# A change to a kernel

A Trainium2 kernel in raw Bass. Each change is traced through the code before it is run; then its result is given, and at the end why.

## The inputs

The reference program's inputs, by name, type and shape:

~~~text
L0_attn_x: float32 [16, 256, 128]
L0_attn_W: float32 [128, 384]
L0_attn_b: float32 [384]
L0_ffn_gamma_light: float32 [128]
L0_ffn_wq_light: float32 [128, 512]
L0_ffn_wkv_light: float32 [128, 1024]
L0_ffn_wo_light: float32 [512, 128]
L0_ffn_q_routing_token: float32 [128]
L0_ffn_kv_routing_token: float32 [128]
L0_ffn_gamma_heavy: float32 [128]
L0_ffn_wq_heavy: float32 [128, 512]
L0_ffn_wkv_heavy: float32 [1024, 128]
L0_ffn_wo_heavy: float32 [512, 128]
L0_c: float32 [16, 128]
L0_wmod: float32 [128, 768]
~~~

## The kernel

This version passes the check below. Parts that the changes do not touch are left out, as marked.

~~~python
from contextlib import ExitStack
import numpy as np
import concourse.bass as bass
from concourse import mybir
from concourse.alu_op_type import AluOpType as ALU
ACT = mybir.ActivationFunctionType
AX = mybir.AxisListType
F32 = mybir.dt.float32
F32R = mybir.dt.float32r
P = 128
B, N, D = 16, 256, 128
C = N // P
HEADS, DH = 8, 64
HID = HEADS * DH
NQ = 128
# ... lines 16 to 21 left out
PAIRS = B // 2
def at_least(eng, sem, value):
# ... lines 24 to 49 stand in the diff
        def sb(name, shape, dt=F32):
            return ctx.enter_context(nc.sbuf_tensor(name, shape, dt))
        def sem(name):
            return ctx.enter_context(nc.semaphore(name))
        ps = [ctx.enter_context(nc.psum_tensor(f"bank{i}", [P, 512], F32)) for i in range(8)]
        xh_dram = nc.dram_tensor("xh_scratch", [B, P, C * D], F32).ap()
        mod_rows_dram = nc.dram_tensor("mod_rows_scratch", [B, 4, D], F32).ap()
        X = sb("X", [P, B, C, D])
        XT_hi = sb("XT_hi", [P, B, N], F32R)
        XT_lo = sb("XT_lo", [P, B, N], F32R)
        ident = sb("ident", [P, P])
        tri = sb("tri", [P, P])
        ones = sb("ones", [P, P])
# ... lines 63 to 65 left out
        mod_bc = sb("mod_bc", [P, B, 4, D])
# ... lines 67 to 76 left out
        wo_l_sb = sb("wo_l_sb", [P, 4, D])
        wo_h_sb = sb("wo_h_sb", [P, 4, D])
        U_w = [sb(f"U_w_{s}", [P, HEADS, D], F32R) for s in ("hi", "lo")]
# ... lines 80 to 82 left out
        S_all = sb("S_all", [P, B, C, 2])
        two = range(2)
        xhs = [sb(f"xhs{i}", [P, C, D]) for i in two]
        R = 2 * B
        S_dense = sb("S_dense", [P, C, R])
        s_rows = sb("s_rows", [R, N])
        smax = sb("smax", [R, 1])
# ... lines 90 to 100 left out
        wsel = sb("wsel", [R, 2, N])
        selT = sb("selT", [P, 2, C, R])
        pos_p = sb("pos_p", [P, C, B])
        pos = sb("pos", [P, C, B])
# ... lines 105 to 111 left out
        late = sb
        sb = lambda name, shape, dt=F32: early.enter_context(nc.sbuf_tensor(name, shape, dt))
# ... lines 114 to 133 left out
        hT = [sb(f"hT{i}", [P, N]) for i in two]
# ... lines 135 to 137 left out
        sm = [sb(f"sm{i}", [P, 3 * P]) for i in two]
# ... lines 139 to 144 left out
        ao = [sb(f"ao{i}", [P, C, D]) for i in two]
# ... lines 146 to 158 left out
        s4 = [sb(f"s4{i}", [P, 4]) for i in two]
# ... lines 160 to 175 stand in the diff
        rt = [sb(f"rt{i}", [P, D]) for i in two]
        ob = [sb(f"ob{i}", [P, C, D]) for i in two]
        x_in = [sem(f"x_in{i}") for i in range(4)]
        c_in, wmod_in, w_at_in, wl_in, wh_in, wo_in = (sem("c_in"), sem("wmod_in"), sem("w_at_in"), sem("wl_in"),
# ... lines 180 to 187 left out
        w_small, w_ps, w_tr, w_prod, v_scaled, w_hi, w_split = (
            sem("w_small"), sem("w_ps"), sem("w_tr"), sem("w_prod"), sem("v_scaled"), sem("w_hi"), sem("w_split"))
# ... lines 190 to 196 left out
        lt = {n: sem("l_" + n) for n in (
            "xt0", "xt1", "up", "vp", "hi", "lo", "v", "Sp", "mx", "p", "ri", "pn", "PTp", "PT", "Op", "oT", "outp", "fin", "x")}
        hv = {n: sem("h_" + n) for n in (
            "xt0", "xt1", "G", "xqp", "xq", "gtp", "gt", "tp", "thi", "tlo", "vp", "v", "Sp", "mx", "p", "ri", "pn",
            "PTp", "PT", "Op", "oT", "outp", "rt", "scp", "fin", "ob", "out0", "out1")}
# ... lines 202 to 207 stand in the diff
        TRANSPOSED = (0, 1, 4)
# ... lines 209 to 213 left out
        def _(sp):
# ... lines 215 to 222 left out
            sp.wait_ge(fix_done, 3)
            sp.dma_start(mod_rows_dram, mod_fix[:, :, :]).then_inc(mod_out, 16)
            sp.wait_ge(mod_out, 16)
# ... lines 226 to 254 stand in the diff
            def store(p, k):
                b = 2 * p + k
                sp.wait_ge(hv["ob"], b + 1)
                sp.dma_start(out[b].rearrange("(c p) d -> p c d", p=P), ob[k][:, :, :]).then_inc(hv[f"out{k}"], 16)
            for p in range(2):
                for k in range(2):
# ... lines 261 to 268 stand in the diff
            for k in range(2):
                sp.wait_ge(hv[f"out{k}"], 16 * PAIRS)
        @block.gpsimd
        def _(pool):
# ... lines 273 to 301 left out
            def modulate(p, k):
# ... lines 303 to 311 left out
                pool.tensor_tensor(h2[k][:, :, :], hm[k][:, :, :],
                                   mod_bc[:, b, 2:3, :].broadcast_to([P, C, D]), ALU.add).then_inc(a["h2"], 1)
            def rms(p, k):
# ... lines 315 to 322 stand in the diff
                q = pr[k % 4][:, :].rearrange("p (h t) -> p h t", h=4)
                pool.tensor_tensor(q, q, rinv[k % 4][:, :, None].broadcast_to([P, 4, P]), ALU.mult)\
                    .then_inc(lt["pn"], 1)
            def add_light(p, k):
                if k % 2 == 0:
                    return
# ... lines 329 to 335 stand in the diff
                q = pr[k % 4][:, :].rearrange("p (h t) -> p h t", h=2)
                pool.tensor_tensor(q, q, rinv[k % 4][:, 0:2, None].broadcast_to([P, 2, N]), ALU.mult)\
                    .then_inc(hv["pn"], 1)
            def add_heavy(p, k):
# ... lines 340 to 342 left out
                pool.wait_ge(hv["fin"], 2 * b + 2)
# ... lines 344 to 350 stand in the diff
            act.dma_start(c_sb[:, :], c).then_inc(c_in, 16)
# ... lines 352 to 418 left out
            def squares(p, k):
# ... lines 420 to 426 left out
            def xt_hi(p, k):
# ... lines 428 to 436 stand in the diff
                act.activation(cd_e[:, :], cd_t[:, :], ACT.Exp, accum_out=cd_sum[:, :]).then_inc(r["e"], 1)
                act.wait_ge(r["e"], n + 1)
                act.activation(cd_ln[:, :], cd_sum[:, :], ACT.Ln).then_inc(r["ln"], 1)
# ... lines 440 to 446 stand in the diff
                if w < 0:
# ... lines 448 to 454 stand in the diff
                act.wait_ge(lt["Op"], g + 1)
                at_least(act, lt["outp"], 2 * b + w - 1)
                act.activation(oT[w][:, 2 * half:2 * half + 2, :],
                               ps[6][:, 0:2 * P].rearrange("p (q t) -> p q t", q=2), ACT.Copy).then_inc(lt["oT"], 1)
            def exps(p, k):
# ... lines 460 to 466 left out
            def cd_act(p, k):
                u = 8 * p + k
                if not isinstance(p, int) or CD_FIRST <= u < CD_FIRST + CD_ITERS:
                    cd_sums(u - CD_FIRST)
# ... lines 471 to 489 stand in the diff
                act.wait_ge(hv["tp"], g + 1)
                act.activation(U[b_par(k)][0][:, 2 * j:2 * j + 2, 0:NQ],
                               ps[0][:, 0:2 * NQ].rearrange("p (h t) -> p h t", h=2), ACT.Copy).then_inc(hv["thi"], 1)
# ... lines 493 to 498 stand in the diff
                                   bias=nmx[k % 4][:, i:i + 1],
                                   accum_out=sums[k % 4][:, i:i + 1]).then_inc(hv["p"], 1)
            def rt_evac(p, k):
                if k % 4 != 3:
# ... lines 503 to 518 stand in the diff
                pe.matmul(out, weights[1], moving[0], start=start, stop=False)
                pe.matmul(out, weights[0], moving[1], start=False, stop=False)
                return pe.matmul(out, weights[0], moving[0], start=False, stop=stop)
# ... lines 522 to 532 left out
            def w_piece(p, k):
                n = 2 * p + k
                if not isinstance(n, int) or n >= len(W_PIECES):
                    return
                if n == 0:
                    pe.wait_ge(col_sb, 2)
                    pe.wait_ge(wl_in, 32)
                else:
                    pe.wait_ge(*evacuated(n - 1))
                if n == 4:
                    pe.wait_ge(wh_in, 80)
                what, light = W_PIECES[n].split()[0], "light" in W_PIECES[n]
                for q in range(4):
                    o = ps[7][:, q * P:(q + 1) * P]
                    if what == "wv":
                        mm = pe.transpose(o, wv_hT[:, q, :], ident[:, :])
                    elif what in ("wq", "wk"):
                        src = wkv_raw[:, 0:HID] if what == "wk" else wq_raw[:, 0 if light else 1, :]
                        mm = pe.transpose(o, src[:, q * P:(q + 1) * P], ident[:, :])
                    else:
                        r0 = DH * (what == "odd")
                        if light:
                            mm = pe.matmul(o, wkT[r0:r0 + DH, q, :], wqT[r0:r0 + DH, 0, q, :], start=True, stop=True)
                        else:
                            mm = pe.matmul(o, wqT[r0:r0 + DH, 1, q, :], wk_hT[r0:r0 + DH, q, :], start=True, stop=True)
                mm.then_inc(w_ps, 1)
# ... lines 559 to 600 left out
            def x_transpose(p, k):
                b = 2 * p + k
                pe.wait_ge(a["xh"], 2 * b + 2)
                at_least(pe, a["xlo"], b)
# ... lines 605 to 629 stand in the diff
                b, w, par = 2 * p + k // 4, k % 4 - 2, b_par(k)
                if w < 0:
                    return
                if w == 0:
                    pe.wait_ge(lt["lo"], 4 * b + 2)
# ... lines 635 to 646 stand in the diff
                       [u[:, 4 * half:4 * half + 4, w * P:(w + 1) * P] for u in U[par]]).then_inc(lt["Sp"], 1)
# ... lines 648 to 653 stand in the diff
                mm.then_inc(lt["PTp"], 1)
            def values(p, k):
                g, b, j, par = 8 * p + k, 2 * p + k // 4, k % 4, b_par(k)
# ... lines 657 to 662 stand in the diff
# ... lines 663 to 667 left out
            def out_light(p, k):
                if k % 2 == 0:
# ... lines 670 to 719 stand in the diff
                                   start=True, stop=True)
                mm.then_inc(hv["tp"], 1)
            def project_vh(p, k):
# ... lines 723 to 734 stand in the diff
                                (XT_hi[:, b, :], XT_lo[:, b, :]))
                mm.then_inc(hv["Sp"], 1)
# ... lines 737 to 742 stand in the diff
                mm.then_inc(hv["PTp"], 1)
            def values_h(p, k):
# ... lines 745 to 750 stand in the diff
                        h = 2 * j + i
                        mm = pe.matmul(ps[6][i * DH:(i + 1) * DH, 0:NQ], V[par][:, w, h * DH:(h + 1) * DH],
# ... lines 753 to 755 left out
            def out_heavy(p, k):
                if k % 4 != 3:
                    return
                g, b, par = 8 * p + k, 2 * p + k // 4, b_par(k)
                pe.wait_ge(hv["oT"], g + 1)
                pe.wait_ge(hv["xq"], min(b + 4, B) if isinstance(b, int) else b + 4)
                if isinstance(b, int) and b + 4 > B:
# ... lines 763 to 769 stand in the diff
                    return
# ... lines 771 to 781 stand in the diff
                (me, ce), (mo, co) = (st[..., 1], st[..., 2]), (st[..., 4], st[..., 5])
                dve.tensor_tensor(t[0], me, mo, ALU.add).then_inc(three, 1)
# ... lines 784 to 850 left out
            def w_prods(p, k):
                n = 2 * p + k - 1
                if not isinstance(n, int) or not 0 <= n <= len(W_PIECES):
                    return
                if n == 4:
                    dve.wait_ge(w_prod, 2)
                    dve.tensor_copy(U_w[0][:, :, :], big[:, :, :]).then_inc(w_hi, 1)
                    dve.wait_ge(w_hi, 2)
                    dve.tensor_tensor(U_w[1][:, :, :], big[:, :, :], U_w[0][:, :, :].bitcast(F32), ALU.subtract)\
                        .then_inc(w_split, 1)
                elif n == 8:
                    dve.wait_ge(w_prod, 5)
                    dve.tensor_copy(VH_w[0][:, :], v_big[:, 1, :]).then_inc(w_hi, 1)
                    dve.wait_ge(w_hi, 3)
                    dve.tensor_tensor(VH_w[1][:, :], v_big[:, 1, :], VH_w[0][:, :].bitcast(F32), ALU.subtract)\
                        .then_inc(w_split, 1)
                elif n not in TRANSPOSED:
                    dve.wait_ge(w_ps, n + 1)
                    if n == 7:
                        dve.tensor_scalar(v_big[:, 1, :], ps[7][:, :], gam_col[:, 1:2], None, ALU.mult).then_inc(w_prod, 1)
                    else:
                        dst, j = (big, 0) if n < 4 else (T_w, 1)
                        i = int("odd" in W_PIECES[n])
                        dve.scalar_tensor_tensor(dst[:, i:HEADS:2, :], ps[7][:, :].rearrange("p (h d) -> p h d", h=4),
                                                 gam_sc[:, j:j + 1], gam_bc[:, j:j + 1, :].broadcast_to([P, 4, D]),
                                                 ALU.mult, ALU.mult).then_inc(w_prod, 1)
            def v_evac(p, k):
# ... lines 878 to 880 left out
                dve.tensor_tensor(va[k][:, :, :], ps[3][:, 0:N].rearrange("p (c d) -> p c d", c=C),
                                  bv_bc[:, None, :].broadcast_to([P, C, D]), ALU.add).then_inc(a["v"], 1)
            def scores_ready(p, k):
# ... lines 884 to 890 stand in the diff
            def mask_max(p, k):
# ... lines 892 to 894 left out
            def neg_max_a(p, k):
# ... lines 896 to 899 left out
            def attn_out(p, k):
# ... lines 901 to 942 left out
                dve.tensor_copy(S_all[:, b, :, :], s4[k][:, :].rearrange("p (c t) -> p c t", c=C)).then_inc(a["S"], 1)
            def xhat(p, k):
# ... lines 945 to 951 left out
            def xt_lo(p, k):
                b = 2 * p + k
# ... lines 954 to 973 stand in the diff
                dve.wait_ge(r["na"], n)
                dve.tensor_tensor(cd_m[:, :], smax[:, :], cd_na[:, :], ALU.min).then_inc(r["m"], 1)
                dve.wait_ge(r["m"], n + 1)
                dve.tensor_scalar(cd_t[:, :], s_rows[:, :], cd_na[:, :], cd_m[:, :], ALU.min, ALU.subtract)\
                    .then_inc(r["t"], 1)
# ... lines 979 to 985 stand in the diff
                dve.wait_ge(lt["Sp"], g + 1)
                dve.tensor_reduce(nmx[k % 4][:, :], ps[2 + k % 2][:, :].rearrange("p (h t) -> p h t", h=4), AX.X,
                                  ALU.max, negate=True).then_inc(lt["mx"], 1)
            def recip(p, k):
                g = 8 * p + k
# ... lines 991 to 996 stand in the diff
                dve.tensor_copy(pt[k % 2][:, :], ps[4 + k % 2][:, :]).then_inc(lt["PT"], 1)
            def finish_light(p, k):
                if k % 2 == 0:
                    return
# ... lines 1001 to 1007 stand in the diff
# ... lines 1008 to 1011 left out
            def cd_dve(p, k):
# ... lines 1013 to 1015 left out
                elif u == CD_FIRST + CD_ITERS:
                    dve.wait_ge(r["ln"], CD_ITERS)
                    dve.tensor_scalar(cd_na[:, :], cd_ln[:, :], cd_m[:, :], log_k[:, :], ALU.add, ALU.subtract)\
# ... lines 1019 to 1051 stand in the diff
                        .then_inc(hv["G"], 1)
            def t_lo(p, k):
                g, b, j, par = 8 * p + k, 2 * p + k // 4, k % 4, b_par(k)
# ... lines 1055 to 1058 left out
            def v_evac_h(p, k):
                b, w, par = 2 * p + k // 4, k % 4 // 2, b_par(k)
# ... lines 1061 to 1068 stand in the diff
                dve.wait_ge(hv["Sp"], g + 1)
                dve.tensor_reduce(nmx[k % 4][:, 0:2], ps[2 + k % 2][:, :].rearrange("p (h t) -> p h t", h=2), AX.X,
                                  ALU.max, negate=True).then_inc(hv["mx"], 1)
            def recip_h(p, k):
                g = 8 * p + k
                dve.wait_ge(hv["p"], 2 * g + 2)
                dve.reciprocal(rinv[k % 4][:, 0:2], sums[k % 4][:, 0:2]).then_inc(hv["ri"], 1)
# ... lines 1076 to 1081 stand in the diff
                if k % 4 != 3:
# ... lines 1083 to 1096 stand in the diff
def kernel(**inputs):
# ... lines 1098 to 1111 left out
~~~

## The check

Each version is built for the chip and then run in the instruction-level simulator with its race detector on. The run must end, and the outputs must be finite and agree with the reference within bounds. A version can fail by a data race, a semaphore race, a deadlock, NaN or inf, wrong values, a read of memory that it has not written, or a refusal by the build. The simulator fills memory that was never written with NaN and refuses most reads of bytes that still belong to an earlier tile.

## Change 1, to the kernel above

~~~diff
--- before.py
+++ after.py
@@ -24,26 +24,47 @@
     if isinstance(value, int) and value <= 0:
         return
     eng.wait_ge(sem, value)
-def run_stages(eng, stages, units, first, last, extra=None):
-    def step(p, k):
+UNITS_A, UNITS_LH = 2, 8
+LOOP_A, LOOP_L, LOOP_H = (5, PAIRS), (3, PAIRS - 1), (3, PAIRS)
+L_AT = UNITS_A * PAIRS
+L_AT_END = L_AT + 7
+SELECTION = UNITS_LH * PAIRS
+H_AT = SELECTION + 3
+H_AT_END = SELECTION + 10
+H_END = UNITS_LH * PAIRS + 13
+def steps(phase, units, first, end):
+    stages, extra = phase
+    for t in range(first, end):
         for lag, f in stages:
-            q, kk = p + (k - lag) // units, (k - lag) % units
-            if isinstance(p, int) and not 0 <= q < PAIRS:
-                continue
-            f(q, kk)
+            if 0 <= t - lag < units * PAIRS:
+                f(*divmod(t - lag, units))
         if extra is not None:
-            extra(p, k)
-    deepest = max(lag for lag, _ in stages)
-    tail = -(-deepest // units)
-    for p in range(first):
+            extra(*divmod(t, units))
+def loop(eng, phase, units, pairs):
+    stages, extra = phase
+    with eng.Fori(*pairs) as p:
         for k in range(units):
-            step(p, k)
-    with eng.Fori(first, last) as p:
-        for k in range(units):
-            step(p, k)
-    for p in range(last, PAIRS + tail):
-        for k in range(units):
-            step(p, k)
+            for lag, f in stages:
+                f(p + (k - lag) // units, (k - lag) % units)
+            if extra is not None:
+                extra(p, k)
+def run_phases(eng, phase_a, phase_l, phase_h):
+    steps(phase_a, UNITS_A, 0, UNITS_A * LOOP_A[0])
+    loop(eng, phase_a, UNITS_A, LOOP_A)
+    for t in range(L_AT, L_AT_END):
+        steps(phase_a, UNITS_A, t, t + 1)
+        steps(phase_l, UNITS_LH, t - L_AT, t - L_AT + 1)
+    steps(phase_l, UNITS_LH, L_AT_END - L_AT, UNITS_LH * LOOP_L[0])
+    loop(eng, phase_l, UNITS_LH, LOOP_L)
+    steps(phase_l, UNITS_LH, UNITS_LH * LOOP_L[1], H_AT)
+    for t in range(H_AT, H_AT_END):
+        steps(phase_h, UNITS_LH, t - H_AT, t - H_AT + 1)
+        steps(phase_l, UNITS_LH, t, t + 1)
+    steps(phase_h, UNITS_LH, H_AT_END - H_AT, UNITS_LH * LOOP_H[0])
+    loop(eng, phase_h, UNITS_LH, LOOP_H)
+    steps(phase_h, UNITS_LH, UNITS_LH * LOOP_H[1], H_END)
+def is_unit(g, *units):
+    return isinstance(g, int) and g in units
 def adaln_routed_attention(nc, x, w_attn, b_attn, gamma_l, wq_l, wkv_l, wo_l, q_tok, kv_tok,
                            gamma_h, wq_h, wkv_h, wo_h, c, wmod, out):
     with ExitStack() as ctx:
@@ -160,16 +181,16 @@
         early.close()
         sb = late
         xt = [[sb(f"xt{i}{s}", [P, N], F32R) for s in ("hi", "lo")] for i in two]
-        xh = [sb(f"xh{i}", [P, C, D]) for i in two]
         U = [[sb(f"U{i}{s}", [P, HEADS, N], F32R) for s in ("hi", "lo")] for i in two]
         V = [sb(f"V{i}", [P, C, HID]) for i in two]
+        pr = [sb(f"pr{i}", [P, 512]) for i in range(4)]
         nmx = [sb(f"nmx{i}", [P, 4]) for i in range(4)]
         sums = [sb(f"sums{i}", [P, 4]) for i in range(4)]
         rinv = [sb(f"rinv{i}", [P, 4]) for i in range(4)]
-        pr = [sb(f"pr{i}", [P, 512]) for i in range(4)]
         pt = [sb(f"pt{i}", [P, 512]) for i in two]
         oT = [sb(f"oT{i}", [P, 4, P]) for i in two]
         tmp = [sb(f"tmp{i}", [P, C, D]) for i in two]
+        xh = [sb(f"xh{i}", [P, C, D]) for i in two]
         G = [sb(f"G{i}", [P, C, NQ]) for i in two]
         GT = [sb(f"GT{i}", [P, C, P]) for i in two]
         xq = [sb(f"xq{i}", [P, NQ]) for i in two]
@@ -202,6 +223,8 @@
         block = ctx.enter_context(nc.Block())
         CD_FIRST = 8 * (PAIRS - 1) - CD_ITERS
         TOP_FIRST = CD_FIRST + CD_ITERS + 2
+        ROWS_AT = B + 4
+        OUT_LAG = 8
         def b_par(k):
             return k // 4
         W_PIECES = ("wq light", "wk light", "even light", "odd light", "wq heavy", "even heavy", "odd heavy", "wv heavy")
@@ -226,29 +249,36 @@
             sp.dma_start(mod_bc[:, :, :, :].rearrange("p b j d -> p (b j d)"),
                          mod_rows_dram.rearrange("b j d -> (b j d)").rearrange("(a n) -> a n", a=1)
                          .broadcast_to([P, B * 4 * D])).then_inc(mod_in, 16)
-            with sp.Fori(0, PAIRS) as p:
-                for k in range(2):
-                    sp.wait_ge(a["xh"], 4 * p + 2 * k + 2)
-                    sp.dma_start(xh_dram[2 * p + k], xhs[k][:, :, :].rearrange("p c d -> p (c d)")).then_inc(a[f"xhd{k}"], 16)
-            sp.wait_ge(a["xlo"], B)
-            sp.wait_ge(w_split, 3)
+            def keep_rows(p, k):
+                sp.wait_ge(a["xh"], 4 * p + 2 * k + 2)
+                sp.dma_start(xh_dram[2 * p + k], xhs[k][:, :, :].rearrange("p c d -> p (c d)")).then_inc(a[f"xhd{k}"], 16)
             def load_light(p, k):
                 b = 2 * p + k
                 at_least(sp, lt["Sp"], 4 * (b - 1))
                 sp.dma_start(xt[k][0][:, :].bitcast(F32), XT_hi[:, b, :].bitcast(F32)).then_inc(lt[f"xt{k}"], 16)
                 sp.dma_start(xt[k][1][:, :].bitcast(F32), XT_lo[:, b, :].bitcast(F32)).then_inc(lt[f"xt{k}"], 16)
+            with sp.Fori(0, PAIRS - 2) as p:
+                for k in range(2):
+                    keep_rows(p, k)
+            sp.wait_ge(w_split, 3)
+            sp.wait_ge(a["xlo"], 2)
             for k in range(2):
                 load_light(0, k)
+            for p in range(PAIRS - 2, PAIRS):
+                for k in range(2):
+                    keep_rows(p, k)
+            sp.wait_ge(a["xlo"], B)
             with sp.Fori(1, PAIRS) as p:
                 for k in range(2):
                     load_light(p, k)
-            sp.wait_ge(lt["Sp"], 4 * B)
             for k in range(2):
                 sp.wait_ge(a[f"xhd{k}"], 16 * PAIRS)
             def load_heavy(p, k):
                 b = 2 * p + k
                 at_least(sp, hv["vp"], 2 * (b - 1))
                 at_least(sp, hv["xqp"], b - 1)
+                if is_unit(b, 0, 1):
+                    sp.wait_ge(lt["Sp"], 4 * (B - 1 + b))
                 sp.dma_start(xt[k][0][:, :].bitcast(F32), XT_hi[:, b, :].bitcast(F32)).then_inc(hv[f"xt{k}"], 16)
                 sp.dma_start(xt[k][1][:, :].bitcast(F32), XT_lo[:, b, :].bitcast(F32)).then_inc(hv[f"xt{k}"], 16)
                 sp.dma_start(xh[k][:, :, :].rearrange("p c d -> p (c d)"), xh_dram[b]).then_inc(hv[f"xt{k}"], 16)
@@ -261,8 +291,8 @@
                     load_heavy(p, k)
             with sp.Fori(2, PAIRS) as p:
                 for k in range(2):
+                    load_heavy(p, k)
                     store(p - 2, k)
-                    load_heavy(p, k)
             for p in range(PAIRS - 2, PAIRS):
                 for k in range(2):
                     store(p, k)
@@ -315,8 +345,6 @@
                 pool.wait_ge(a["ssc"], 2 * p + k + 1)
                 at_least(pool, a["xh"], 2 * (2 * p + k - 1))
                 pool.tensor_tensor(rn[k][:, :], ssc[k][:, :], neg_half[:, 0:C], ALU.pow).then_inc(a["rn"], 1)
-            run_stages(pool, [(4, residual), (5, modulate), (4, ln2_rstd), (6, rms)], 2, 5, PAIRS)
-            pool.wait_ge(a["xlo"], B)
             def normalise(p, k):
                 g = 8 * p + k
                 pool.wait_ge(lt["ri"], g + 1)
@@ -329,7 +357,6 @@
                 b, w = 2 * p + k // 4, k % 4 // 2
                 pool.wait_ge(lt["fin"], 2 * b + w + 1)
                 pool.tensor_tensor(X[:, b, w, :], X[:, b, w, :], tmp[w][:, 0, :], ALU.add).then_inc(lt["x"], 1)
-            run_stages(pool, [(5, normalise), (9, add_light)], 8, 3, PAIRS)
             def normalise_h(p, k):
                 g = 8 * p + k
                 pool.wait_ge(hv["ri"], g + 1)
@@ -344,7 +371,9 @@
                 at_least(pool, hv[f"out{b_par(k)}"], 16 * p)
                 pool.tensor_tensor(ob[b_par(k)][:, :, :], X[:, b], tmp[b_par(k)][:, :, :], ALU.add)\
                     .then_inc(hv["ob"], 1)
-            run_stages(pool, [(3, normalise_h), (11, add_heavy)], 8, 3, PAIRS)
+            run_phases(pool, ([(4, residual), (5, modulate), (4, ln2_rstd), (6, rms)], None),
+                       ([(5, normalise), (9, add_light)], None),
+                       ([(3, normalise_h), (11, add_heavy)], None))
         @block.scalar
         def _(act):
             act.preload_act_table_set("natural_log_exp_and_others")
@@ -428,9 +457,6 @@
                 b = 2 * p + k
                 act.wait_ge(a["xp"], b + 1)
                 act.activation(XT_hi[:, b, :], ps[1][:, 0:N], ACT.Copy).then_inc(a["xhi"], 1)
-            run_stages(act, [(2, qk_evac), (1, h_evac), (6, squares), (3, exps_a), (5, ln2), (0, ln1), (3, pt_evac_a),
-                             (7, xt_hi)], 2, 5, PAIRS, extra=w_evac)
-            act.wait_ge(a["xlo"], B)
             def cd_sums(n):
                 act.wait_ge(r["t"], n + 1)
                 at_least(act, r["ln"], n)
@@ -440,7 +466,7 @@
             def u_hi(p, k):
                 b, j = 2 * p + k // 4, k % 4
                 act.wait_ge(lt["up"], 4 * b + j + 1)
-                act.activation(U[b_par(k)][0][:, 2 * j:2 * j + 2, :], ps[j == 1][:, :].rearrange("p (h t) -> p h t", h=2),
+                act.activation(U[b_par(k)][0][:, 2 * j:2 * j + 2, :], ps[7 * (j == 1)][:, :].rearrange("p (h t) -> p h t", h=2),
                                ACT.Copy).then_inc(lt["hi"], 1)
             def v_evac_l(p, k):
                 b, w = 2 * p + k // 4, k % 4 - 2
@@ -448,7 +474,7 @@
                     return
                 act.wait_ge(lt["vp"], 2 * b + w + 1)
                 at_least(act, lt["Op"], 4 * (b - 2) + 2 * (w + 1))
-                act.activation(V[b_par(k)][:, w, :], ps[1][:, :], ACT.Copy).then_inc(lt["v"], 1)
+                act.activation(V[b_par(k)][:, w, :], ps[7][:, :], ACT.Copy).then_inc(lt["v"], 1)
             def o_evac(p, k):
                 g, b, j = 8 * p + k, 2 * p + k // 4, k % 4
                 w, half = j // 2, j % 2
@@ -471,19 +497,26 @@
                 elif u == CD_FIRST + CD_ITERS + 1:
                     act.wait_ge(r["tf"], 1)
                     act.activation(score[:, :], cd_t[:, :], ACT.Exp).then_inc(r["sc"], 1)
-            run_stages(act, [(7, o_evac), (1, v_evac_l), (0, u_hi), (0, cd_act), (3, exps)], 8, 3, PAIRS - 1)
+            def pt_evac_act(p, k):
+                if not is_unit(p, PAIRS - 1):
+                    return
+                g = 8 * p + k
+                act.wait_ge(lt["PTp"], g + 1)
+                act.wait_ge(lt["Op"], g - 1)
+                act.wait_ge(lt["PT"], g)
+                act.activation(pt[k % 2][:, :], ps[4 + k % 2][:, :], ACT.Copy).then_inc(lt["PT"], 1)
             def xq_evac(p, k):
                 if k % 4:
                     return
                 b = 2 * p + k // 4
                 act.wait_ge(hv["xqp"], b + 1)
-                act.activation(xq[b_par(k)][:, :], ps[7][:, 0:NQ], ACT.Copy).then_inc(hv["xq"], 1)
+                act.activation(xq[b_par(k)][:, :], ps[1][:, 0:NQ], ACT.Copy).then_inc(hv["xq"], 1)
             def gt_evac(p, k):
                 if k % 4:
                     return
                 b = 2 * p + k // 4
                 act.wait_ge(hv["gtp"], b + 1)
-                act.activation(GT[b_par(k)][:, :, :], ps[7][:, P:3 * P].rearrange("p (c t) -> p c t", c=C),
+                act.activation(GT[b_par(k)][:, :, :], ps[1][:, P:3 * P].rearrange("p (c t) -> p c t", c=C),
                                ACT.Copy).then_inc(hv["gt"], 1)
             def t_hi(p, k):
                 g, j = 8 * p + k, k % 4
@@ -493,6 +526,8 @@
             def exps_h(p, k):
                 g = 8 * p + k
                 act.wait_ge(hv["mx"], g + 1)
+                if is_unit(g, 0, 1, 2, 3):
+                    act.wait_ge(lt["PTp"], 8 * PAIRS - 3 + g)
                 at_least(act, hv["PTp"], g - 3)
                 for i in range(2):
                     act.activation(pr[k % 4][:, i * N:(i + 1) * N], ps[2 + k % 2][:, i * N:(i + 1) * N], ACT.Exp,
@@ -503,16 +538,18 @@
                     return
                 b = 2 * p + k // 4
                 act.wait_ge(hv["outp"], b + 1)
-                act.activation(rt[b_par(k)][:, :], ps[7][:, 0:D], ACT.Copy).then_inc(hv["rt"], 1)
+                act.activation(rt[b_par(k)][:, :], ps[1][:, 0:D], ACT.Copy).then_inc(hv["rt"], 1)
             def pt_evac_h(p, k):
                 g = 8 * p + k
                 act.wait_ge(hv["PTp"], g + 1)
+                if is_unit(g, 0):
+                    act.wait_ge(lt["Op"], 8 * PAIRS)
                 at_least(act, hv["Op"], g - 1)
                 act.activation(pt[k % 2][:, :], ps[4 + k % 2][:, :], ACT.Copy).then_inc(hv["PT"], 1)
-            act.wait_ge(lt["Op"], 8 * PAIRS)
-            act.wait_ge(lt["PT"], 8 * PAIRS)
-            run_stages(act, [(0, xq_evac), (10, rt_evac), (5, pt_evac_h), (0, t_hi), (7, gt_evac), (2, exps_h)],
-                       8, 3, PAIRS)
+            run_phases(act, ([(2, qk_evac), (1, h_evac), (6, squares), (3, exps_a), (5, ln2), (0, ln1), (3, pt_evac_a),
+                              (7, xt_hi)], w_evac),
+                       ([(7, o_evac), (1, v_evac_l), (0, u_hi), (6, pt_evac_act), (0, cd_act), (3, exps)], None),
+                       ([(0, xq_evac), (10, rt_evac), (5, pt_evac_h), (0, t_hi), (7, gt_evac), (2, exps_h)], None))
         @block.tensor
         def _(pe):
             def triple(out, weights, moving, start=True, stop=True):
@@ -605,25 +642,29 @@
                 for i in range(C):
                     mm = pe.transpose(ps[1][:, i * P:(i + 1) * P], xhs[k][:, i, :], ident[:, :])
                 mm.then_inc(a["xp"], 1)
-            run_stages(pe, [(0, h_transpose), (2, value_a), (3, values_a), (1, scores_a), (0, query_key), (6, x_transpose),
-                            (2, p_transpose_a)], 2, 5, PAIRS, extra=w_piece)
-            pe.wait_ge(r["Sd"], 2)
-            for i in range(C):
-                mm = pe.transpose(ps[7][0:R, i * P:(i + 1) * P], S_dense[:, i, :], ident[:, :])
-            mm.then_inc(r["Sp"], 1)
-            pe.wait_ge(r["rows"], 1)
-            pe.wait_ge(a["xlo"], B)
-            pe.wait_ge(a["ao"], 2 * B)
-            pe.wait_ge(w_split, 3)
-            pe.wait_ge(wo_in, 32)
+            def score_rows(p, k):
+                pe.wait_ge(r["Sd"], 2)
+                pe.wait_ge(a["ao"], 2 * B)
+                for i in range(C):
+                    mm = pe.transpose(ps[6][0:R, i * P:(i + 1) * P], S_dense[:, i, :], ident[:, :])
+                mm.then_inc(r["Sp"], 1)
+            def extra_a(p, k):
+                w_piece(p, k)
+                if is_unit(2 * p + k, ROWS_AT + 1):
+                    score_rows(p, k)
             def project(p, k):
                 b, j = 2 * p + k // 4, k % 4
+                if is_unit(j, 0) and is_unit(b, 0, 1, 2):
+                    pe.wait_ge(a["xlo"], b + 1 if b < 2 else B)
+                if is_unit(b, 0) and j == 0:
+                    pe.wait_ge(a["hT"], B)
+                    pe.wait_ge(w_split, 3)
                 if j == 1:
                     at_least(pe, lt["v"], 2 * b)
                 else:
                     at_least(pe, lt["lo"], 4 * b + (0, None, 1, 3)[j])
                 for i in range(2):
-                    mm = triple(ps[j == 1][:, i * N:(i + 1) * N], [u[:, 2 * j + i, :] for u in U_w],
+                    mm = triple(ps[7 * (j == 1)][:, i * N:(i + 1) * N], [u[:, 2 * j + i, :] for u in U_w],
                                 (XT_hi[:, b, :], XT_lo[:, b, :]))
                 mm.then_inc(lt["up"], 1)
             def project_v(p, k):
@@ -635,12 +676,16 @@
                 else:
                     pe.wait_ge(lt["v"], 2 * b + 1)
                 pe.wait_ge(lt[f"xt{par}"], 32 * (p + 1))
-                triple(ps[1][:, :], [t[:, w * P:(w + 1) * P] for t in xt[par]],
+                triple(ps[7][:, :], [t[:, w * P:(w + 1) * P] for t in xt[par]],
                        [v[:, :] for v in V_w]).then_inc(lt["vp"], 1)
             def scores(p, k):
                 g, b, j, par = 8 * p + k, 2 * p + k // 4, k % 4, b_par(k)
                 w, half = j // 2, j % 2
                 pe.wait_ge(lt["lo"], 4 * b + (2 if j == 0 else 4))
+                if is_unit(g, 0):
+                    pe.wait_ge(a["qkT"], 2 * B)
+                if is_unit(g, 1):
+                    pe.wait_ge(a["v"], B)
                 at_least(pe, lt["p"], 4 * (g - 1))
                 triple(ps[2 + k % 2][:, :].rearrange("p (h t) -> p h t", h=4),
                        [t[:, w * P:(w + 1) * P] for t in xt[par]],
@@ -648,6 +693,10 @@
             def p_transpose(p, k):
                 g = 8 * p + k
                 pe.wait_ge(lt["pn"], g + 1)
+                if is_unit(g, 0):
+                    pe.wait_ge(a["sm"], 2 * B)
+                if is_unit(g, 1):
+                    pe.wait_ge(a["PT"], B)
                 at_least(pe, lt["PT"], g - 1)
                 for i in range(4):
                     mm = pe.transpose(ps[4 + k % 2][:, i * P:(i + 1) * P], pr[k % 4][:, i * P:(i + 1) * P], ident[:, :])
@@ -657,6 +706,8 @@
                 w, half = j // 2, j % 2
                 pe.wait_ge(lt["PT"], g + 1)
                 pe.wait_ge(lt["v"], 2 * b + w + 1)
+                if is_unit(g, 0):
+                    pe.wait_ge(r["rows"], 1)
                 at_least(pe, lt["oT"], g)
                 for q in range(2):
                     for i in range(2):
@@ -670,50 +721,57 @@
                     return
                 g, b, w = 8 * p + k, 2 * p + k // 4, k % 4 // 2
                 pe.wait_ge(lt["oT"], g + 1)
+                if is_unit(g, 1):
+                    pe.wait_ge(a["xlo"], B)
+                    pe.wait_ge(wo_in, 32)
                 at_least(pe, lt["fin"], 2 * b + w)
+                if isinstance(g, int) and g + OUT_LAG >= H_AT:
+                    pe.wait_ge(hv["xq"], (g + OUT_LAG - H_AT) // 4 + 1)
                 for q in range(4):
-                    mm = pe.matmul(ps[7][:, 0:D], oT[w][:, q, :], wo_l_sb[:, q, :], start=(q == 0), stop=(q == 3))
+                    mm = pe.matmul(ps[1][:, 0:D], oT[w][:, q, :], wo_l_sb[:, q, :], start=(q == 0), stop=(q == 3))
                 mm.then_inc(lt["outp"], 1)
-            run_stages(pe, [(3, scores), (0, project), (8, out_light), (5, p_transpose), (6, values), (0, project_v)],
-                       8, 3, PAIRS - 1)
-            pe.wait_ge(r["w"], 2)
-            pe.wait_ge(lt["fin"], 2 * B)
-            for n in range(2):
-                for i in range(C):
-                    mm = pe.transpose(ps[7][:, (n * C + i) * R:(n * C + i + 1) * R], wsel[:, n, i * P:(i + 1) * P],
-                                      ident[0:R, 0:R])
-            mm.then_inc(r["selp"], 1)
-            pe.wait_ge(r["selT"], 1)
-            pe.matmul(ps[7][:, 0:B], tri[:, :], selT[:, 1, 0, 0:B], start=True, stop=True)
-            pe.matmul(ps[7][:, B:2 * B], tri[:, :], selT[:, 1, 1, 0:B], start=True, stop=False)
-            pe.matmul(ps[7][:, B:2 * B], ones[:, :], selT[:, 1, 0, 0:B], start=False, stop=True).then_inc(r["cum"], 1)
-            pe.wait_ge(r["pp"], 1)
-            pe.wait_ge(lt["lo"], 4 * B)
-            pe.wait_ge(lt["v"], 2 * B)
-            pe.wait_ge(lt["p"], 32 * PAIRS)
-            pe.wait_ge(lt["PT"], 8 * PAIRS)
-            pe.wait_ge(lt["oT"], 8 * PAIRS)
+            def selection(p, k):
+                u = 8 * p + k
+                if is_unit(u, SELECTION + 1):
+                    pe.wait_ge(r["w"], 2)
+                    pe.wait_ge(lt["lo"], 4 * B)
+                    for n in range(2):
+                        for i in range(C):
+                            mm = pe.transpose(ps[0][:, (n * C + i) * R:(n * C + i + 1) * R],
+                                              wsel[:, n, i * P:(i + 1) * P], ident[0:R, 0:R])
+                    mm.then_inc(r["selp"], 1)
+                if is_unit(u, SELECTION + 2):
+                    pe.wait_ge(r["selT"], 1)
+                    pe.matmul(ps[0][:, 0:B], tri[:, :], selT[:, 1, 0, 0:B], start=True, stop=True)
+                    pe.matmul(ps[0][:, B:2 * B], tri[:, :], selT[:, 1, 1, 0:B], start=True, stop=False)
+                    pe.matmul(ps[0][:, B:2 * B], ones[:, :], selT[:, 1, 0, 0:B], start=False, stop=True).then_inc(r["cum"], 1)
             def gather(p, k):
                 if k % 4:
                     return
                 b, par = 2 * p + k // 4, b_par(k)
                 pe.wait_ge(hv["G"], 2 * b + 2)
                 pe.wait_ge(hv[f"xt{par}"], 48 * (p + 1))
+                if is_unit(b, 0, 1, 2):
+                    pe.wait_ge(lt["fin"], min(2 * B, (H_AT + 4 * b - OUT_LAG) // 2))
                 at_least(pe, hv["gt"], b - 1)
                 for i in range(C):
-                    mm = pe.matmul(ps[7][:, 0:NQ], xh[par][:, i, :], G[par][:, i, :], start=(i == 0), stop=(i == C - 1))
+                    mm = pe.matmul(ps[1][:, 0:NQ], xh[par][:, i, :], G[par][:, i, :], start=(i == 0), stop=(i == C - 1))
                 mm.then_inc(hv["xqp"], 1)
             def g_transpose(p, k):
                 if k % 4:
                     return
                 b, par = 2 * p + k // 4, b_par(k)
+                if is_unit(b, 0):
+                    pe.wait_ge(lt["fin"], 2 * B)
                 at_least(pe, hv["fin"], 2 * (b - 1))
                 for i in range(C):
-                    mm = pe.transpose(ps[7][:, P + i * P:P + (i + 1) * P], G[par][:, i, :], ident[:, :])
+                    mm = pe.transpose(ps[1][:, P + i * P:P + (i + 1) * P], G[par][:, i, :], ident[:, :])
                 mm.then_inc(hv["gtp"], 1)
             def project_h(p, k):
                 g, b, j, par = 8 * p + k, 2 * p + k // 4, k % 4, b_par(k)
                 pe.wait_ge(hv["xq"], b + 1)
+                if is_unit(g, 0):
+                    pe.wait_ge(r["pp"], 1)
                 at_least(pe, hv["tlo"], g)
                 for i in range(2):
                     mm = pe.matmul(ps[0][:, i * NQ:(i + 1) * NQ], T_w[:, 2 * j + i, :], xq[par][:, :],
@@ -723,12 +781,16 @@
                 b, w, par = 2 * p + k // 4, k % 4 // 2, b_par(k)
                 if k % 2 == 0:
                     return
+                if is_unit(b, 0) and w == 0:
+                    pe.wait_ge(lt["v"], 2 * B)
                 at_least(pe, hv["v"], 2 * b + w)
-                triple(ps[1][:, :], [t[:, w * P:(w + 1) * P] for t in xt[par]],
+                triple(ps[7][:, :], [t[:, w * P:(w + 1) * P] for t in xt[par]],
                        [v[:, :] for v in VH_w]).then_inc(hv["vp"], 1)
             def scores_h(p, k):
                 g, b, j, par = 8 * p + k, 2 * p + k // 4, k % 4, b_par(k)
                 pe.wait_ge(hv["tlo"], g + 1)
+                if is_unit(g, 0):
+                    pe.wait_ge(lt["p"], 32 * PAIRS)
                 at_least(pe, hv["p"], 2 * (g - 1))
                 for i in range(2):
                     mm = triple(ps[2 + k % 2][:, i * N:(i + 1) * N], [u[:, 2 * j + i, 0:NQ] for u in U[par]],
@@ -737,6 +799,8 @@
             def p_transpose_h(p, k):
                 g = 8 * p + k
                 pe.wait_ge(hv["pn"], g + 1)
+                if is_unit(g, 0):
+                    pe.wait_ge(lt["PT"], 8 * PAIRS)
                 at_least(pe, hv["PT"], g - 1)
                 for i in range(4):
                     mm = pe.transpose(ps[4 + k % 2][:, i * P:(i + 1) * P], pr[k % 4][:, i * P:(i + 1) * P], ident[:, :])
@@ -745,6 +809,8 @@
                 g, b, j, par = 8 * p + k, 2 * p + k // 4, k % 4, b_par(k)
                 pe.wait_ge(hv["PT"], g + 1)
                 pe.wait_ge(hv["v"], 2 * b + 2)
+                if is_unit(g, 0):
+                    pe.wait_ge(lt["oT"], 8 * PAIRS)
                 at_least(pe, hv["oT"], g)
                 for w in range(C):
                     for i in range(2):
@@ -763,7 +829,7 @@
                     pe.wait_ge(hv["gt"], min(b + 2, B))
                     pe.wait_ge(hv["fin"], 2 * b)
                 for q in range(4):
-                    mm = pe.matmul(ps[7][:, 0:D], oT[par][:, q, :], wo_h_sb[:, q, :], start=(q == 0), stop=(q == 3))
+                    mm = pe.matmul(ps[1][:, 0:D], oT[par][:, q, :], wo_h_sb[:, q, :], start=(q == 0), stop=(q == 3))
                 mm.then_inc(hv["outp"], 1)
             def scatter(p, k):
                 if k % 4 != 3:
@@ -771,11 +837,15 @@
                 b, par = 2 * p + k // 4, b_par(k)
                 pe.wait_ge(hv["rt"], b + 1)
                 for i in range(C):
-                    mm = pe.matmul(ps[7][:, P + i * P:P + (i + 1) * P], GT[par][:, i, :], rt[par][:, :],
+                    mm = pe.matmul(ps[1][:, P + i * P:P + (i + 1) * P], GT[par][:, i, :], rt[par][:, :],
                                    start=True, stop=True)
                 mm.then_inc(hv["scp"], 1)
-            run_stages(pe, [(6, values_h), (0, gather), (0, project_vh), (7, g_transpose), (4, p_transpose_h),
-                            (0, project_h), (9, out_heavy), (10, scatter), (1, scores_h)], 8, 3, PAIRS)
+            run_phases(pe, ([(0, h_transpose), (2, value_a), (3, values_a), (1, scores_a), (0, query_key), (6, x_transpose),
+                             (2, p_transpose_a)], extra_a),
+                       ([(3, scores), (0, project), (OUT_LAG, out_light), (5, p_transpose), (6, values), (0, project_v)],
+                        selection),
+                       ([(6, values_h), (0, gather), (0, project_vh), (7, g_transpose), (4, p_transpose_h),
+                         (0, project_h), (9, out_heavy), (10, scatter), (1, scores_h)], None))
         @block.vector
         def _(dve):
             def mean_var(st, t, mean, ve, three, six, seven, base=0):
@@ -884,7 +954,7 @@
                 dve.wait_ge(a["Sp"], 2 * p + k + 1)
             def stats_ready(p, k):
                 dve.wait_ge(a["st"], 2 * (2 * p + k) + 2)
-            def recip(p, k):
+            def recip_a(p, k):
                 b = 2 * p + k
                 dve.wait_ge(a["p"], 2 * b + 2)
                 dve.reciprocal(rinva[k][:, :], suma[k][:, :]).then_inc(a["ri"], 1)
@@ -954,20 +1024,24 @@
                 dve.wait_ge(a["xhi"], b + 1)
                 dve.tensor_tensor(XT_lo[:, b, :], ps[1][:, 0:N], XT_hi[:, b, :].bitcast(F32), ALU.subtract)\
                     .then_inc(a["xlo"], 1)
-            run_stages(dve, [(2, scores_ready), (4, stats_ready), (3, recip), (2, mask_max), (4, aggregate), (4, var_eps),
-                             (2, neg_max_a), (5, route), (3, attn_out), (4, neg_mean_rstd2), (5, keep_scores), (6, xhat),
-                             (7, xt_lo), (2, v_evac), (3, ln2_stats)], 2, 5, PAIRS, extra=w_prods)
-            dve.wait_ge(a["S"], B)
-            dve.wait_ge(a["xlo"], B)
-            for t in range(2):
-                dve.tensor_copy(S_dense[:, :, t * B:(t + 1) * B], S_all[:, :, :, t].rearrange("p b c -> p c b"))\
-                    .then_inc(r["Sd"], 1)
-            dve.wait_ge(r["Sp"], 1)
-            dve.tensor_copy(s_rows[:, :], ps[7][0:R, 0:N]).then_inc(r["rows"], 1)
-            dve.wait_ge(r["rows"], 1)
-            dve.tensor_reduce(smax[:, :], s_rows[:, :], AX.X, ALU.max).then_inc(r["smax"], 1)
-            dve.wait_ge(r["smax"], 1)
+            def score_rows(n):
+                if n == 0:
+                    dve.wait_ge(a["S"], B)
+                    for t in range(2):
+                        dve.tensor_copy(S_dense[:, :, t * B:(t + 1) * B], S_all[:, :, :, t].rearrange("p b c -> p c b"))\
+                            .then_inc(r["Sd"], 1)
+                else:
+                    dve.wait_ge(r["Sp"], 1)
+                    dve.tensor_copy(s_rows[:, :], ps[6][0:R, 0:N]).then_inc(r["rows"], 1)
+                    dve.wait_ge(r["rows"], 1)
+                    dve.tensor_reduce(smax[:, :], s_rows[:, :], AX.X, ALU.max).then_inc(r["smax"], 1)
+            def extra_a(p, k):
+                w_prods(p, k)
+                if is_unit(2 * p + k, ROWS_AT, ROWS_AT + 1):
+                    score_rows(2 * p + k - ROWS_AT)
             def cd_next(n):
+                if is_unit(n, 1):
+                    dve.wait_ge(r["smax"], 1)
                 dve.wait_ge(r["ln"], n)
                 dve.tensor_scalar(cd_na[:, :], cd_ln[:, :], cd_m[:, :], log_k[:, :], ALU.add, ALU.subtract)\
                     .then_inc(r["na"], 1)
@@ -979,7 +1053,7 @@
             def u_lo(p, k):
                 b, j, par = 2 * p + k // 4, k % 4, b_par(k)
                 dve.wait_ge(lt["hi"], 4 * b + j + 1)
-                dve.tensor_tensor(U[par][1][:, 2 * j:2 * j + 2, :], ps[j == 1][:, :].rearrange("p (h t) -> p h t", h=2),
+                dve.tensor_tensor(U[par][1][:, 2 * j:2 * j + 2, :], ps[7 * (j == 1)][:, :].rearrange("p (h t) -> p h t", h=2),
                                   U[par][0][:, 2 * j:2 * j + 2, :].bitcast(F32), ALU.subtract).then_inc(lt["lo"], 1)
             def neg_max(p, k):
                 g = 8 * p + k
@@ -991,6 +1065,8 @@
                 dve.wait_ge(lt["p"], 4 * g + 4)
                 dve.reciprocal(rinv[k % 4][:, :], sums[k % 4][:, :]).then_inc(lt["ri"], 1)
             def pt_evac(p, k):
+                if is_unit(p, PAIRS - 1):
+                    return
                 g = 8 * p + k
                 dve.wait_ge(lt["PTp"], g + 1)
                 at_least(dve, lt["Op"], g - 1)
@@ -1001,7 +1077,7 @@
                 b, w = 2 * p + k // 4, k % 4 // 2
                 dve.wait_ge(lt["outp"], 2 * b + w + 1)
                 at_least(dve, lt["x"], 2 * b + w - 1)
-                dve.tensor_tensor(tmp[w][:, 0, :], ps[7][:, 0:D], mod_bc[:, b, 3, :], ALU.mult).then_inc(lt["fin"], 1)
+                dve.tensor_tensor(tmp[w][:, 0, :], ps[1][:, 0:D], mod_bc[:, b, 3, :], ALU.mult).then_inc(lt["fin"], 1)
             def top_round(n):
                 src = score if n == 0 else left[(n + 1) % 2]
                 if n:
@@ -1019,33 +1095,35 @@
                         .then_inc(r["na"], 1)
                     dve.wait_ge(r["na"], CD_ITERS)
                     dve.tensor_scalar(cd_t[:, :], s_rows[:, :], cd_na[:, :], 0.0, ALU.subtract, ALU.min).then_inc(r["tf"], 1)
-                elif TOP_FIRST <= u < 8 * PAIRS:
+                elif TOP_FIRST <= u < SELECTION:
                     if u == TOP_FIRST:
                         dve.wait_ge(r["sc"], 1)
                     for n in range(3 * (u - TOP_FIRST), min(3 * (u - TOP_FIRST + 1), NQ // 8)):
                         top_round(n)
-                elif u == 8 * PAIRS:
+                elif u == SELECTION:
                     dve.tensor_scalar(w1m[:, :], score[:, :], -1.0, 1.0, ALU.mult, ALU.add).then_inc(r["w1"], 1)
                     dve.wait_ge(r["w1"], 1)
                     dve.tensor_tensor(wsel[:, 0, :], score[:, :], w1m[:, :], ALU.add).then_inc(r["w"], 1)
                     dve.wait_ge(r["left"], NQ // 8)
                     dve.tensor_scalar(wsel[:, 1, :], left[(NQ // 8 - 1) % 2][:, :], -1.0, None, ALU.is_equal)\
                         .then_inc(r["w"], 1)
-            run_stages(dve, [(5, recip), (9, finish_light), (1, u_lo), (6, pt_evac), (3, neg_max)], 8, 3, PAIRS - 1,
-                       extra=cd_dve)
-            dve.wait_ge(r["selp"], 1)
-            dve.tensor_copy(selT[:, :, :, :].rearrange("p n c r -> p (n c r)"), ps[7][:, 0:2 * C * R]).then_inc(r["selT"], 1)
-            dve.wait_ge(r["cum"], 1)
-            dve.wait_ge(r["selT"], 1)
-            dve.tensor_tensor(pos_p[:, :, :], ps[7][:, 0:C * B].rearrange("p (c b) -> p c b", c=C),
-                              selT[:, 1, :, 0:B], ALU.mult).then_inc(r["pp"], 1)
-            dve.wait_ge(r["pp"], 1)
-            dve.tensor_scalar(pos[:, :, :], pos_p[:, :, :], -1.0, None, ALU.add).then_inc(r["pos"], 1)
-            dve.wait_ge(r["pos"], 1)
+                elif u == SELECTION + 1:
+                    dve.wait_ge(r["selp"], 1)
+                    dve.tensor_copy(selT[:, :, :, :].rearrange("p n c r -> p (n c r)"), ps[0][:, 0:2 * C * R])\
+                        .then_inc(r["selT"], 1)
+                elif u == SELECTION + 2:
+                    dve.wait_ge(r["cum"], 1)
+                    dve.wait_ge(r["selT"], 1)
+                    dve.tensor_tensor(pos_p[:, :, :], ps[0][:, 0:C * B].rearrange("p (c b) -> p c b", c=C),
+                                      selT[:, 1, :, 0:B], ALU.mult).then_inc(r["pp"], 1)
+                    dve.wait_ge(r["pp"], 1)
+                    dve.tensor_scalar(pos[:, :, :], pos_p[:, :, :], -1.0, None, ALU.add).then_inc(r["pos"], 1)
             def one_hot(p, k):
                 if k % 4:
                     return
                 b, par = 2 * p + k // 4, b_par(k)
+                if is_unit(b, 0):
+                    dve.wait_ge(r["pos"], 1)
                 at_least(dve, hv["gtp"], b - 1)
                 for i in range(C):
                     dve.tensor_scalar(G[par][:, i, :], iota[:, :], pos[:, i, bass.ds(b, 1)], None, ALU.is_equal)\
@@ -1061,8 +1139,10 @@
                 if k % 2 == 0:
                     return
                 dve.wait_ge(hv["vp"], 2 * b + w + 1)
+                if is_unit(b, 0, 1):
+                    dve.wait_ge(lt["Op"], 4 * (B - 1 + b))
                 at_least(dve, hv["Op"], 4 * (b - 1))
-                dve.tensor_scalar(V[par][:, w, :], ps[1][:, :], selT[:, 0, w, bass.ds(B + b, 1)], None, ALU.mult)\
+                dve.tensor_scalar(V[par][:, w, :], ps[7][:, :], selT[:, 0, w, bass.ds(B + b, 1)], None, ALU.mult)\
                     .then_inc(hv["v"], 1)
             def neg_max_h(p, k):
                 g = 8 * p + k
@@ -1076,6 +1156,8 @@
             def o_evac_h(p, k):
                 g, b, j, par = 8 * p + k, 2 * p + k // 4, k % 4, b_par(k)
                 dve.wait_ge(hv["Op"], g + 1)
+                if is_unit(g, 0):
+                    dve.wait_ge(lt["outp"], 2 * B)
                 at_least(dve, hv["outp"], b - 1)
                 dve.tensor_copy(oT[par][:, j, :], ps[6][:, 0:NQ]).then_inc(hv["oT"], 1)
             def finish_heavy(p, k):
@@ -1083,14 +1165,19 @@
                     return
                 b, par = 2 * p + k // 4, b_par(k)
                 dve.wait_ge(hv["scp"], b + 1)
+                if is_unit(b, 0):
+                    dve.wait_ge(lt["x"], 2 * B)
                 at_least(dve, hv["ob"], b - 1)
                 for i in range(C):
-                    dve.scalar_tensor_tensor(tmp[par][:, i, :], ps[7][:, P + i * P:P + (i + 1) * P],
+                    dve.scalar_tensor_tensor(tmp[par][:, i, :], ps[1][:, P + i * P:P + (i + 1) * P],
                                              selT[:, 0, i, bass.ds(b, 1)], mod_bc[:, b, 3, :], ALU.mult, ALU.mult)\
                         .then_inc(hv["fin"], 1)
-            dve.wait_ge(lt["x"], 2 * B)
-            run_stages(dve, [(7, o_evac_h), (12, finish_heavy), (1, v_evac_h), (0, one_hot), (1, t_lo), (2, neg_max_h),
-                             (3, recip_h)], 8, 3, PAIRS)
+            run_phases(dve, ([(2, scores_ready), (4, stats_ready), (3, recip_a), (2, mask_max), (4, aggregate), (4, var_eps),
+                              (2, neg_max_a), (5, route), (3, attn_out), (4, neg_mean_rstd2), (5, keep_scores), (6, xhat),
+                              (7, xt_lo), (2, v_evac), (3, ln2_stats)], extra_a),
+                       ([(5, recip), (9, finish_light), (1, u_lo), (6, pt_evac), (3, neg_max)], cd_dve),
+                       ([(7, o_evac_h), (12, finish_heavy), (1, v_evac_h), (0, one_hot), (1, t_lo), (2, neg_max_h),
+                         (3, recip_h)], None))
 _INS = ["L0_attn_x", "L0_attn_W", "L0_attn_b", "L0_ffn_gamma_light", "L0_ffn_wq_light", "L0_ffn_wkv_light",
         "L0_ffn_wo_light", "L0_ffn_q_routing_token", "L0_ffn_kv_routing_token", "L0_ffn_gamma_heavy",
         "L0_ffn_wq_heavy", "L0_ffn_wkv_heavy", "L0_ffn_wo_heavy", "L0_c", "L0_wmod"]
~~~

### Trace

1. The hunks in order.
   - `run_stages` becomes `steps`, `loop` and `run_phases`, which overlap the tail of A with the first units of L and the tail of L with the first units of H.
   - `pr` moves ahead of `nmx`, and `xh` moves behind `tmp`.
   - `ROWS_AT` = 20 and `OUT_LAG` = 8 are new.
   - SP splits `keep_rows`, loads light data earlier and swaps load and store.
   - Pool loses its wait between phases A and L.
   - ACT: light banks 1→7, `pt_evac_act`, heavy bank 7→1, first-unit waits.
   - PE: score rows on ps[6], selection on ps[0], out_light on ps[1], many `is_unit` waits.
   - DVE: `score_rows`, `cd_next` wait, `pt_evac` skipping the last pair, selection in `cd_dve`, first-unit waits.

2. Trip counts. PAIRS = 8, so A runs t = 0..9, then loop p = 5..7 (t = 10..15), then 16..22. The deepest A lag is 7, and 15+7 = 22, covered. L units 0..6 share those steps, 7..23 follow, loop p = 3..6 covers 24..55, then 56..66, and 67..73 overlap H units 0..6. The deepest L lag is 9, giving 72, covered. H: 7..23, loop 24..63, then 64..76; 63+12 = 75, covered. The stages inside each loop start at nonnegative units (24-12 > 0).

3. Do banks clash between A and L? `project` unit 0 waits `a["hT"]` B and `w_split` 3 before banks 0 and 7; `scores` waits `a["qkT"]` 2B (bank 2) and `a["v"]` B (bank 3; `v_evac` reads ps[3]). `p_transpose` waits `a["sm"]` 2B and `a["PT"]` B. Bank 1 is still used by `x_transpose` until t = 22; `out_light` g = 1 waits `a["xlo"]` B, while light V now goes to ps[7]. The readers of banks 0, 2, 4 and 5 in phase A are partly unprinted, but semaphore names and counts match the producers' lags.

4. Score rows. `keep_scores` has lag 5, so b = 15 falls at t = 20, and DVE's extra follows it, waiting `a["S"]` B. PE transposes at 21 after `Sd` 2 and `ao` 2B; DVE at 21 waits `r["Sp"]` 1. PE reaches 21 needing only DVE work through t = 20 there: no cycle. `values` g = 0 (t = 22) reuses ps[6] after `r["rows"]` 1.

5. Could `is_unit(n, 1)` miss the wait on `smax`? `r["na"]` is awaited at n, and the final one at CD_ITERS, so n = 0 performs no `na`; the first read of smax in `cd_next` is n = 1. The wait acts only if that unit is unrolled, that is CD_FIRST + 1 < 24. `CD_ITERS` is not printed. The loop runs CD for every symbolic unit 24..55 without n = 0 special handling, so CD_FIRST ≤ 23; only the exact value 23 would lose the wait. Nothing printed shows that value.

6. SP order. `xhat` of batch 14 may need `keep_rows(6,0)`, which now sits behind `w_split` 3, `xlo` 2 and two light loads. `w_split` ends at w_prods n = 8, t = 9; `xlo` 2 comes at t = 8. No block there. Heavy: `load_heavy(b)` before `store(b-4)`. The load needs `vp` 2(b-1), that is batch b-2, while `add_heavy` of batch b-2 is what needs store b-4. Project_vh of b-2 comes at its own units 1 and 3, before that add, so the chain advances. At b = 4: load waits vp 6, store 0 follows, batch 2's add then passes.

7. `pt_evac_act`. Inside the loop the pair is at most 6 and symbolic, so ACT returns and DVE copies. In unrolled code g = 56..63 goes to ACT and DVE returns, so each unit is copied once. ACT waits `PT` ≥ g, hence the shared semaphore's increments are ordered; `Op` ≥ g-1 frees pt. ACT at t needs PTp from PE at t-1; PE values at t needs PT from ACT at t. ACT's `u_hi` before it needs `project`, which PE issues before `values`. No cycle.

8. Selection. DVE at 64 writes wsel; PE at 65 waits `r["w"]` 2 and `lo` 4B, then uses bank 0; DVE at 65 copies selT. PE at 66 waits selT and writes the cumulative counts: the second group has start, then start=False, with no other start between them in that bank. `project_h` g = 0 waits `pp` 1 before reusing bank 0, and `one_hot` b = 0 waits `pos`.

9. Bank 1 at L/H is the tightest place. Gather b = 0 at t = 67 waits fin (67-8)//2 = 29; out_light has issued odd g through 57, which is 29, and DVE finishes it at 66. Out_light g = 59 waits `xq` 1. Then g = 61 waits 1; gather b = 1 at 71 waits fin (71-8)//2 = 31, the odd units through 61; g = 63 waits xq 4//4+1 = 2. Gather b = 2 waits 32, `g_transpose` b = 0 (t = 74) waits 32. Each reader is done before the next PE write, and the two readers alternate.

10. SBUF reuse L→H. xt: `Sp` 60 and 64 match batches 14 and 15. V: `Op` 60 and 64. pr: PTp 61..64 for g = 0..3. pt: `Op` 64 on ACT. oT: `outp` 32 before `o_evac_h`. tmp: `x` 32. nmx: `scores_h` waits `p` 256 before neg_max_h. rinv: the PTp wait in `exps_h` implies the normalise is over. U: `t_hi` waits `tp`, and PE issued all light scores by t = 66; the Trainium skill's tensor-engine page has matmuls start and end in program order, so the old U reads are over.

11. Progress of those waits: `exps_h` g = 0 (t = 69) needs p_transpose g = 60 (65); `scores_h` at 68 needs exps g = 63 (66); `p_transpose_h` at 71 needs PT 64 (ACT 69); `pt_evac_h` at 72 needs Op 64 (69); `values_h` at 73 needs oT 64 (ACT 70). All earlier.

12. Late buffers over the early ones. `early.close()` lets xt, U, V, pr and the rest lie on phase-A memory. In the new order xt, U, V and pr take 4+32+8+8 = 52 KiB first, written from t = 16 while A batches are in flight. The early list (lines 114 to 133 and others) is left out, so what lies under them cannot be computed. The weight staging is covered by `w_split` 3; xh, now behind tmp, is written after SP's `xlo` B. Whether a small A buffer lies under pr, nmx, pt or oT stays open.

13. Wo and X: `wo_in` 32 and `xlo` B precede the first out_light, so `add_light` on X[0] trails phase A.

14. Weighing: no printed line gives a fault. The riskiest new access is the interleaved bank 1, closed by `pe.wait_ge(hv["xq"], (g + OUT_LAG - H_AT) // 4 + 1)` and the matching `fin` waits. The remaining doubt is an SBUF alias race from step 12. The forecast is a pass.

Verdict before the run: it passes the check (chance of passing: 69 in 100).

### Result

The version deadlocked.

~~~text
DeadlockException: Deadlock detected!
simulate(): machine quiescent with 7 timeline(s) still parked — deadlock:
  Core 0: ACT waits for PE, PE waits for ACT.
  The program has branches, so an instruction said to be still to come may never run.
  Core 0: ACT is stuck at I-1330 (Activation, kernel.py:469): l_up (Sem198) is 0 and must be >= 1. PE I-3007 (Matmult, kernel.py:558) would add 1, but comes 16 instructions after I-2987, where PE is stuck; 39 more instructions would add to it.
  Core 0: PE is stuck at I-2987 (EventSemaphore, just before kernel.py:620): a_qkT (Sem145) is 30 and must be >= 32. ACT I-1333 (Activation, kernel.py:431) would add 1, but comes 2 instructions after I-1330, where ACT is stuck; 1 more instruction would add to it.
  Core 0: DVE is stuck at I-6170 (EventSemaphore, just before kernel.py:1011): a_ss (Sem165) is 22 and must be >= 24. ACT I-1338 (Activation, kernel.py:454) would add 1, but comes 5 instructions after I-1330, where ACT is stuck; 9 more instructions would add to it.
  Core 0: SP is stuck at I-7692 (FusedRegOps, just before kernel.py:254): a_xh (Sem170) is 20 and must be >= 22. DVE I-6177 (TensorScalarPtr, kernel.py:1020) would add 1, but comes 4 instructions after I-6170, where DVE is stuck; 11 more instructions would add to it.
  Core 0: PL is stuck at I-471 (TensorTensor, kernel.py:337): a_hn (Sem162) is 24 and must be >= 26. ACT I-1347 (Activation, kernel.py:419) would add 1, but comes 11 instructions after I-1330, where ACT is stuck; 7 more instructions would add to it.
~~~

## Trying a fix

PE's `a_qkT` ≥ 32 is batch 15; lag 1 of `scores_a` puts it at t = 16 (the wait's line is left out, so likely). `qk_evac` has lag 2, so ACT supplies it at t = 17. `run_phases` puts ACT's L unit 0 before that: `u_hi` waits `l_up` ≥ 1 from `project`, which PE issues after its A step 16. DVE likewise stands at t = 16 on `a_ss` ≥ 24, which ACT's `squares` (lag 6, batch 11) gives at t = 17; SP and Pool follow. In phase A, ACT's step t + 1 serves step t of PE and DVE; in L the numbers match. The new overlap loop pairs equal t. A repair can run ACT's A step t + 1 before L unit t - 16. Reordering PE alone would make `project_v` wait on DVE behind `attn_out`.

~~~diff
--- before.py
+++ after.py
@@ -49,9 +49,10 @@
             if extra is not None:
                 extra(p, k)
-def run_phases(eng, phase_a, phase_l, phase_h):
+def run_phases(eng, phase_a, phase_l, phase_h, ahead=0):
     steps(phase_a, UNITS_A, 0, UNITS_A * LOOP_A[0])
     loop(eng, phase_a, UNITS_A, LOOP_A)
+    steps(phase_a, UNITS_A, L_AT, L_AT + ahead)
     for t in range(L_AT, L_AT_END):
-        steps(phase_a, UNITS_A, t, t + 1)
+        steps(phase_a, UNITS_A, t + ahead, t + ahead + 1)
         steps(phase_l, UNITS_LH, t - L_AT, t - L_AT + 1)
     steps(phase_l, UNITS_LH, L_AT_END - L_AT, UNITS_LH * LOOP_L[0])
@@ -550,5 +551,5 @@
                               (7, xt_hi)], w_evac),
                        ([(7, o_evac), (1, v_evac_l), (0, u_hi), (6, pt_evac_act), (0, cd_act), (3, exps)], None),
-                       ([(0, xq_evac), (10, rt_evac), (5, pt_evac_h), (0, t_hi), (7, gt_evac), (2, exps_h)], None))
+                       ([(0, xq_evac), (10, rt_evac), (5, pt_evac_h), (0, t_hi), (7, gt_evac), (2, exps_h)], None), 1)
         @block.tensor
         def _(pe):
~~~

ACT reaches `qk_evac` and `squares` of its step 17 before `u_hi` 0, and each later overlap step likewise, so PE and DVE can finish A before L. Pool's A ends at t = 21, ahead of its first `normalise`. No count changes; `w_evac` gets one further call at t = 23, likely a no-op. H and L pair by equal steps and their waits close. The main risk is a race over unprinted early buffers, hidden until now. Chance of passing: 75 in 100.

The patched version passed the check.

The run bears out the pairing: with ACT's phase A one step ahead, the wait is met and no second fault shows, though the patched version was not run on a chip. The two hunks act together. The patch cures the fault and keeps all seven overlapped steps; ACT's light units 0 to 6 only start behind one more step of A. That `squares` supplies `a_ss` and that `w_evac` does nothing at t = 23 were guesses at left-out lines. The try's sentence that ACT's step t + 1 serves step t of PE and DVE holds for some pairs only: `exps_a` and `recip_a` have equal lags, and so have `xt_hi` and `xt_lo`.

## Why change 1 failed

Each engine meets its waits in program order, a rule that the code and the message bear out. Before the change `run_stages` finished all of A, tail included, before ACT's first light unit, so a lag of one step between engines did no harm. A chip would be expected to hang too: the Trainium skill's page "Debugging Trainium Hangs" names an unsatisfiable set of semaphore waits as a usual cause.

The trace in hindsight. Step 3 went wrong. It closed the A/L overlap with "semaphore names and counts match the producers' lags", which checks bank reuse but never whether the engines can advance. Step 11 did that progress check for L/H only, and step 4 did it only for the score rows. No step lined up ACT against PE at t = 16.

Step 4's reason is also false, though its order holds: before its score rows at t = 21 PE runs `x_transpose` of batch 15, which likely waits on DVE's `(6, xhat)` at t = 21, not 20. That stage stands before DVE's extra, so it makes no cycle. Step 3 dates the last `x_transpose` loosely: it is at t = 21, and its readers `xt_hi` and `xt_lo` are at 22.

The printed stage lists were enough to raise the question: `(1, scores_a)` on PE, `(2, qk_evac)` and `(0, u_hi)` on ACT, `(0, project)` on PE, with `steps(phase_a, ...)` before `steps(phase_l, ...)`. So step 14 was wrong to leave an SBUF alias race as the only remaining doubt.

The pair `(2, p_transpose_a)` and `(3, exps_a)` likely made a second such cycle, already at t = 16 through `u_hi` unit 0 (PE transposes batch 14 at 16 and ACT makes its exponentials at 17), and again at t = 17 through unit 1. No run showed it by itself; the patched version, in which ACT's A runs one step ahead, clears it as well.

To carry over. When two software-pipelined phases are interleaved in one loop of steps, compare each consumer with its producer on another engine in the order in which the steps now run, first of all where the consumer's lag is the smaller one. Check that no wait that now stands ahead of the producer needs, directly or through other engines, something issued behind the consumer.
